# Ordering the two halves of the local-window score matmuls in the attention phase of a raw Bass attention-plus-MoE kernel

A Trainium2 kernel in raw Bass, reviewed for correctness before it was run.

## The reference

~~~python
import numpy as np
import jax
import jax.numpy as jnp
def _softmax(x, axis=-1):
    return jax.nn.softmax(x, axis=axis)
def _gelu(x):
    return jax.nn.gelu(x, approximate=True)
def _silu(x):
    return jax.nn.silu(x)
def _sigmoid(x):
    return jax.nn.sigmoid(x)
def _layernorm(x, axis=-1, eps=1e-05):
    m = jnp.mean(x, axis=axis, keepdims=True)
    v = jnp.var(x, axis=axis, keepdims=True)
    return (x - m) / jnp.sqrt(v + eps)
def _scatter_add(tgt, idx, src, axis=0):
    return tgt.at[idx].add(src)
def _segment_sum(src, seg, n):
    return jax.ops.segment_sum(src, seg, n)
kernel_name = 'mk_seq_postln_d1_jaxref_r8_0e5d3e'
def setup_inputs(seed: int=0):
    np.random.seed(seed)
    _w = jnp.asarray
    def _L0_attn_setup():
        import jax, jax.numpy as jnp
        import numpy as np
        D_MODEL = 128
        N_HEADS = 16
        LATENT_HEADS = 8
        LATENT_DIM = 64
        N_LATENTS = 64
        WINDOW = 32
        HEAD_DIM = D_MODEL // N_HEADS
        LAT_HD = LATENT_DIM // LATENT_HEADS
        B, S = (2, 512)
        def _pool_to_latents(x):
            Bx, Sx, C = x.shape
            chunk = max(1, Sx // N_LATENTS)
            return x.reshape(Bx, N_LATENTS, chunk, C).mean(axis=2)
        def _local_window_attn(Q, K, V):
            Bx, H, Sx, D = Q.shape
            W = WINDOW
            nb = Sx // W
            Qb = Q.reshape(Bx, H, nb, W, D)
            Kp = jnp.pad(K, ((0, 0), (0, 0), (W, 0), (0, 0))).reshape(Bx, H, nb + 1, W, D)
            Vp = jnp.pad(V, ((0, 0), (0, 0), (W, 0), (0, 0))).reshape(Bx, H, nb + 1, W, D)
            Kw = jnp.concatenate([Kp[:, :, :-1], Kp[:, :, 1:]], axis=3)
            Vw = jnp.concatenate([Vp[:, :, :-1], Vp[:, :, 1:]], axis=3)
            i = jnp.arange(W)[:, None]
            j = jnp.arange(2 * W)[None, :]
            base = (j > i) & (j <= i + W)
            blk0 = (jnp.arange(nb) > 0)[:, None, None] | (j >= W)[None, :, :]
            mask = base[None, :, :] & blk0
            sc = jnp.einsum('bhnid,bhnjd->bhnij', Qb, Kw) / np.sqrt(D).astype(np.float32)
            sc = jnp.where(mask[None, None], sc, -jnp.inf)
            p = jax.nn.softmax(sc, axis=-1)
            out = jnp.einsum('bhnij,bhnjd->bhnid', p, Vw)
            return out.reshape(Bx, H, Sx, D)
        key = jax.random.key(seed)
        ks = jax.random.split(key, 11)
        std = 0.02
        w = lambda k, shp: jax.random.normal(k, shp, jnp.float32) * std
        return {'x': jax.random.normal(ks[0], (B, S, D_MODEL), jnp.float32), 'wq': w(ks[1], (D_MODEL, D_MODEL)), 'wk': w(ks[2], (D_MODEL, D_MODEL)), 'wv': w(ks[3], (D_MODEL, D_MODEL)), 'wgq': w(ks[4], (D_MODEL, LATENT_DIM)), 'wgk': w(ks[5], (D_MODEL, LATENT_DIM)), 'wgv': w(ks[6], (D_MODEL, LATENT_DIM)), 'r_out_w': w(ks[7], (LATENT_DIM, D_MODEL)), 'gate_local_w': w(ks[8], (N_HEADS, HEAD_DIM)), 'gate_remote_w': w(ks[9], (N_HEADS, HEAD_DIM)), 'w_out': w(ks[10], (D_MODEL, D_MODEL))}
    _L0_attn_in = _L0_attn_setup()
    def _L0_ffn_setup():
        import jax, jax.numpy as jnp
        import numpy as np
        HIDDEN = 128
        NUM_EXPERTS = 8
        TOP_K = 2
        B, S = (2, 256)
        key = jax.random.key(seed)
        k1, k2, k3, k4, k5 = jax.random.split(key, 5)
        d, dff, E = (HIDDEN, 4 * HIDDEN, NUM_EXPERTS)
        x = jax.random.normal(k1, (B, S, d), dtype=jnp.float32)
        W1 = jax.random.normal(k2, (E, d, dff), dtype=jnp.float32) * (1.0 / np.sqrt(d))
        b1 = jax.random.normal(k3, (E, dff), dtype=jnp.float32) * 0.01
        W2 = jax.random.normal(k4, (E, dff, d), dtype=jnp.float32) * (1.0 / np.sqrt(dff))
        b2 = jax.random.normal(k5, (E, d), dtype=jnp.float32) * 0.01
        return {'x': x, 'W1': W1, 'b1': b1, 'W2': W2, 'b2': b2}
    _L0_ffn_in = _L0_ffn_setup()
    _d = {'L0_attn_x': _L0_attn_in['x'], 'L0_attn_wq': _L0_attn_in['wq'], 'L0_attn_wk': _L0_attn_in['wk'], 'L0_attn_wv': _L0_attn_in['wv'], 'L0_attn_wgq': _L0_attn_in['wgq'], 'L0_attn_wgk': _L0_attn_in['wgk'], 'L0_attn_wgv': _L0_attn_in['wgv'], 'L0_attn_r_out_w': _L0_attn_in['r_out_w'], 'L0_attn_gate_local_w': _L0_attn_in['gate_local_w'], 'L0_attn_gate_remote_w': _L0_attn_in['gate_remote_w'], 'L0_attn_w_out': _L0_attn_in['w_out'], 'L0_ffn_W1': _L0_ffn_in['W1'], 'L0_ffn_b1': _L0_ffn_in['b1'], 'L0_ffn_W2': _L0_ffn_in['W2'], 'L0_ffn_b2': _L0_ffn_in['b2']}
    _x0 = _d['L0_attn_x']
    _d['L0_attn_x'] = jax.random.normal(jax.random.fold_in(jax.random.key(seed), 1), (4, 512, 128), dtype=_x0.dtype)
    del _x0
    return _d
def reference(L0_attn_x, L0_attn_wq, L0_attn_wk, L0_attn_wv, L0_attn_wgq, L0_attn_wgk, L0_attn_wgv, L0_attn_r_out_w, L0_attn_gate_local_w, L0_attn_gate_remote_w, L0_attn_w_out, L0_ffn_W1, L0_ffn_b1, L0_ffn_W2, L0_ffn_b2):
    def _L0_attn_ref(x, wq, wk, wv, wgq, wgk, wgv, r_out_w, gate_local_w, gate_remote_w, w_out):
        import jax, jax.numpy as jnp
        import numpy as np
        D_MODEL = 128
        N_HEADS = 16
        LATENT_HEADS = 8
        LATENT_DIM = 64
        N_LATENTS = 64
        WINDOW = 32
        HEAD_DIM = D_MODEL // N_HEADS
        LAT_HD = LATENT_DIM // LATENT_HEADS
        B, S = (2, 512)
        def _pool_to_latents(x):
            Bx, Sx, C = x.shape
            chunk = max(1, Sx // N_LATENTS)
            return x.reshape(Bx, N_LATENTS, chunk, C).mean(axis=2)
        def _local_window_attn(Q, K, V):
            Bx, H, Sx, D = Q.shape
            W = WINDOW
            nb = Sx // W
            Qb = Q.reshape(Bx, H, nb, W, D)
            Kp = jnp.pad(K, ((0, 0), (0, 0), (W, 0), (0, 0))).reshape(Bx, H, nb + 1, W, D)
            Vp = jnp.pad(V, ((0, 0), (0, 0), (W, 0), (0, 0))).reshape(Bx, H, nb + 1, W, D)
            Kw = jnp.concatenate([Kp[:, :, :-1], Kp[:, :, 1:]], axis=3)
            Vw = jnp.concatenate([Vp[:, :, :-1], Vp[:, :, 1:]], axis=3)
            i = jnp.arange(W)[:, None]
            j = jnp.arange(2 * W)[None, :]
            base = (j > i) & (j <= i + W)
            blk0 = (jnp.arange(nb) > 0)[:, None, None] | (j >= W)[None, :, :]
            mask = base[None, :, :] & blk0
            sc = jnp.einsum('bhnid,bhnjd->bhnij', Qb, Kw) / np.sqrt(D).astype(np.float32)
            sc = jnp.where(mask[None, None], sc, -jnp.inf)
            p = jax.nn.softmax(sc, axis=-1)
            out = jnp.einsum('bhnij,bhnjd->bhnid', p, Vw)
            return out.reshape(Bx, H, Sx, D)
        Bx, Sx, _ = x.shape
        chunk = max(1, Sx // N_LATENTS)
        Q = (x @ wq).reshape(Bx, Sx, N_HEADS, HEAD_DIM).transpose(0, 2, 1, 3)
        K = (x @ wk).reshape(Bx, Sx, N_HEADS, HEAD_DIM).transpose(0, 2, 1, 3)
        V = (x @ wv).reshape(Bx, Sx, N_HEADS, HEAD_DIM).transpose(0, 2, 1, 3)
        local = _local_window_attn(Q, K, V)
        GQ = (x @ wgq).reshape(Bx, Sx, LATENT_HEADS, LAT_HD).transpose(0, 2, 1, 3)
        GK = _pool_to_latents(x @ wgk).reshape(Bx, N_LATENTS, LATENT_HEADS, LAT_HD).transpose(0, 2, 1, 3)
        GV = _pool_to_latents(x @ wgv).reshape(Bx, N_LATENTS, LATENT_HEADS, LAT_HD).transpose(0, 2, 1, 3)
        lsc = jnp.einsum('bhsd,bhnd->bhsn', GQ, GK) / np.sqrt(LAT_HD).astype(np.float32)
        lmask = jnp.arange(N_LATENTS)[None, :] <= (jnp.arange(Sx) // chunk)[:, None]
        lsc = jnp.where(lmask[None, None], lsc, -jnp.inf)
        lp = jax.nn.softmax(lsc, axis=-1)
        rem = jnp.einsum('bhsn,bhnd->bhsd', lp, GV)
        rem = rem.transpose(0, 2, 1, 3).reshape(Bx, Sx, LATENT_DIM) @ r_out_w
        rem = rem.reshape(Bx, Sx, N_HEADS, HEAD_DIM).transpose(0, 2, 1, 3)
        gl = jax.nn.sigmoid(jnp.einsum('bhsd,hd->bhs', Q, gate_local_w))[..., None]
        gr = jax.nn.sigmoid(jnp.einsum('bhsd,hd->bhs', Q, gate_remote_w))[..., None]
        out = gl * local + gr * rem
        out = out.transpose(0, 2, 1, 3).reshape(Bx, Sx, D_MODEL)
        return out @ w_out
    def _L0_ffn_ref(x, W1, b1, W2, b2):
        import jax, jax.numpy as jnp
        import numpy as np
        HIDDEN = 128
        NUM_EXPERTS = 8
        TOP_K = 2
        B, S = (2, 256)
        Bm, Sm, d = x.shape
        E = W1.shape[0]
        x_flat = x.reshape(-1, d)
        h = jnp.mod(x_flat[:, :TOP_K].sum(axis=1).astype(jnp.int32), E)
        sel = jnp.stack([h, jnp.mod(h + 1, E)], axis=1)
        def step(acc, params):
            e, W1e, b1e, W2e, b2e = params
            w = jnp.any(sel == e, axis=1).astype(x.dtype) / TOP_K
            y = jnp.maximum(x_flat @ W1e + b1e, 0.0) @ W2e + b2e
            return (acc + w[:, None] * y, None)
        init = jnp.zeros_like(x_flat)
        out_flat, _ = jax.lax.scan(step, init, (jnp.arange(E), W1, b1, W2, b2))
        return out_flat.reshape(Bm, Sm, d)
    x = L0_attn_x
    x = _layernorm(x + _L0_attn_ref(x, L0_attn_wq, L0_attn_wk, L0_attn_wv, L0_attn_wgq, L0_attn_wgk, L0_attn_wgv, L0_attn_r_out_w, L0_attn_gate_local_w, L0_attn_gate_remote_w, L0_attn_w_out), axis=-1)
    x = _layernorm(x + _L0_ffn_ref(x, L0_ffn_W1, L0_ffn_b1, L0_ffn_W2, L0_ffn_b2), axis=-1)
    return x
_drawn_inputs = setup_inputs
def setup_inputs(seed=0):
    import zlib
    import numpy as np
    out = dict(_drawn_inputs(seed))
    spreads = {}
    factors = {'L0_attn_wq': 8.0,
     'L0_attn_wk': 7.371,
     'L0_attn_wv': 3.114,
     'L0_attn_wgq': 8.0,
     'L0_attn_wgk': 8.0,
     'L0_attn_wgv': 7.367,
     'L0_attn_r_out_w': 7.57,
     'L0_attn_gate_local_w': 8.0,
     'L0_attn_gate_remote_w': 8.0,
     'L0_attn_w_out': 2.752,
     'L0_ffn_b1': 8.0,
     'L0_ffn_b2': 8.0}
    for name, (base, spread) in spreads.items():
        noise = np.random.default_rng([zlib.crc32(name.encode()), seed]).standard_normal(out[name].shape)
        drawn = base * np.exp(spread * noise) if base else spread * noise
        out[name] = jnp.asarray(drawn.astype(out[name].dtype))
    for name, factor in factors.items():
        out[name] = (out[name] * factor).astype(out[name].dtype)
    return out
~~~

## The kernel before

This version failed with a data race:

~~~text
PsumBankConflict: PSUM bank conflict (core 0): PE WRITE(bS0) and the earlier PE WRITE(bS0) both use PSUM bank 0, partitions 0-31, and nothing orders them: the earlier instruction is PE instruction #23 and engine PE is only synchronized with PE instructions through #6. PSUM collision: two Tensor Engine matmuls from different row tiles (stationary operands at SBUF partitions 0 and 32, tiling mode 32x32) write the same PSUM bank quadrant (partitions 0-31 and 0-31) without ordering. The PE array runs different row tiles of one tiling mode concurrently; on trn2 this is NRT error 1004 (PSUM_COLLISION) at 4 or more fp32 columns per matmul and silently wrong sums at 1-2 columns. Order the two with a semaphore wait, or put them on different banks. (neuron-cc's scheduler fences such pairs, in a pass concourse does not run; Tile serializes the accesses to each PSUM bank.)
Prior Instruction I-3081 :  PE Matmult wait:S[pj_free]>=3 out=[dt.float32@bS0_set:[[512, 32], [1, 256]]] in=[dt.float32@Kx_set:[[4352, 32], [544, 4], [1, 64]], dt.float32@QT_set:[[1024, 32], [1, 32]]] start_tensor_calc=True stop_tensor_calc=False tile_size=(32, 32) tile_position=(0, 0) 
Current Instruction I-3092 :  PE Matmult out=[dt.float32@bS0_set+256:[[512, 32], [1, 256]]] in=[dt.float32@Kx_set+139264:[[4352, 32], [544, 4], [1, 64]], dt.float32@QT_set+32768:[[1024, 32], [1, 32]]] start_tensor_calc=False stop_tensor_calc=True tile_size=(32, 32) tile_position=(32, 0) 
~~~

Parts that the change does not touch are left out, as marked.

~~~python
from contextlib import ExitStack
import concourse.bass as bass
from concourse import mybir
ALU = mybir.AluOpType
ACT = mybir.ActivationFunctionType
AX = mybir.AxisListType
F32 = mybir.dt.float32
BF16 = mybir.dt.bfloat16
I32 = mybir.dt.int32
U32 = mybir.dt.uint32
P = 128
NEG = -1.0e30
ROUND = 12582912.0
def bass_windowed_latent_attention_hash_moe(
    nc, x, wq, wk, wv, wgq, wgk, wgv, r_out_w, gate_l, gate_r, w_out, W1, b1, W2, b2, out, seg,
):
    NB, S, D = x.shape
    H, HD = gate_l.shape
    LD = wgq.shape[1]
    LH = LD // HD
    W = 32
    NL = 64
    CH = S // NL
    E, _, F = W1.shape
    FC = F // P
    KT_ = S // P
    T = NB * KT_
    BLK = P // W
    HP = H // 2
    LP = LH // 2
    PW = 2 * HD + 2
    SCALE = float(HD) ** -0.5
    EPS = 1e-5
    SEG = seg.shape[0] // E
    BA = FC // 2
    RING = 4
    XW = D + 1
    with ExitStack() as ctx:
        def sb(name, shape, dt=F32):
            return ctx.enter_context(nc.sbuf_tensor(name, shape, dt))
        def bank(name, dt=F32):
            return ctx.enter_context(nc.psum_tensor(name, [P, 512], dt))
        def sem(name):
            return ctx.enter_context(nc.semaphore(name))
        x_tok = sb("x_tok", [P, T, D])
        wq_s, wk_s, wv_s, wout_s = (sb(n, [P, P]) for n in ("wq_s", "wk_s", "wv_s", "wout_s"))
        wgq_s, wgk_s = (sb(n, [P, P]) for n in ("wgq_s", "wgk_s"))
        wgv_s = sb("wgv_s", [P, LD])
        rout_s = sb("rout_s", [P, P])
        gcol = sb("gcol", [P, 2])
        ident = sb("ident", [P, P])
        warm = sb("warm", [1, 1])
        half = sb("half", [P, 2])
        blk16 = sb("blk16", [P, H])
        slot4 = sb("slot4", [P, 4])
        gmat = sb("gmat", [P, 2 * H])
        sel_l = sb("sel_l", [P, P], BF16)
        neg_l = sb("neg_l", [P, 2, 2 * W], BF16)
        sel_r = sb("sel_r", [P, P], BF16)
        neg_r = sb("neg_r", [P, KT_, NL], BF16)
        xT = sb("xT", [P, 2, W + S])
        KT = sb("KT", [P, 2, S])
        QT = sb("QT", [P, 2, S])
        Kx = sb("Kx", [P, 2, 4, W + S])
        xp = sb("xp", [P, 2, NL])
        GQT = sb("GQT", [P, 2, S])
        GKs = sb("GKs", [P, 2, NL])
        GKx = sb("GKx", [P, 2, LH, NL])
        GVx = sb("GVx", [P, 2, LP, PW])
        gex = sb("gex", [P, 2, KT_, 2 * H])
        gat = sb("gat", [P, 2, KT_, 2 * H])
        Vx = sb("Vx", [P, 2, BLK, HP, PW])
        Pr = sb("Pr", [P, 2, 3, 512])
        PTs = sb("PTs", [P, 3, 4, P])
        mx = sb("mx", [P, 3, 8])
        rs = sb("rs", [P, 2, HP + LP, 2])
        grs = sb("grs", [P, 2, H])
        loc = sb("loc", [P, 2, D])
        rem = sb("rem", [P, 2, P])
        remT = sb("remT", [P, P])
        att0 = sb("att0", [P, D])
        att = sb("att", [P, D])
        attT = sb("attT", [P, P])
        y = sb("y", [P, 2, D])
        st = sb("st", [P, 2, 6])
        mv = sb("mv", [P, 2, 2])
        rstd = sb("rstd", [P, 2, 1])
        x1 = sb("x1", [P, T, XW])
        before = sb("before", [P, P], BF16)
        ones = sb("ones", [P, P], BF16)
        eint = sb("eint", [P, 2 * E], I32)
        efl = sb("efl", [P, 2 * E])
        tsum = sb("tsum", [P, KT_])
        near = sb("near", [P, KT_])
        off = sb("off", [P, KT_])
        over = sb("over", [P, KT_])
        frac = sb("frac", [P, KT_])
        onehot = sb("onehot", [P, KT_, E], BF16)
        ranks = sb("ranks", [P, KT_ + 1, E])
        nextrow = sb("nextrow", [P, E])
        cand = sb("cand", [P, KT_, E])
        posf = sb("posf", [P, KT_])
        pos = sb("pos", [P, T], U32)
        padrows = sb("padrows", [P, XW])
        Z = E
        tiles = sb("tiles", [1, 4, Z + E + 1])
        tail_table = sb("tail_table", [1, E], I32)
        tile_table = sb("tile_table", [1, E + 1], I32)
        w1_s = sb("w1_s", [P, E, F])
        w2_s = sb("w2_s", [P, E, FC, D])
        b1r = sb("b1r", [E * FC, P])
        b1c = sb("b1c", [P, E * FC])
        b2r = sb("b2r", [P, E, D])
        b2s = sb("b2s", [P, E, D])
        xs = sb("xs", [P, XW])
        xk = sb("xk", [P, RING * XW])
        xsT = sb("xsT", [P, P])
        ha = sb("ha", [P, FC, P])
        hb = sb("hb", [P, FC, P])
        ysum = sb("ysum", [P, D])
        y2 = sb("y2", [P, D])
        st2 = sb("st2", [P, 6])
        mv2 = sb("mv2", [P, 2])
        rstd2 = sb("rstd2", [P, 1])
        yo = sb("yo", [P, D])
        idx = sb("idx", [P, 1], U32)
        bS = [bank(f"bS{j}") for j in range(3)]
        bT = [bank(f"bT{j}") for j in range(2)]
        bV = bank("bV")
        bJ = bank("bJ")
        bL = bank("bL")
        rT, rM, aT, wO = (bL[:, i * P:(i + 1) * P] for i in range(4))
        bA, bB, bX, bY, bC = bS[0], bS[1], bS[2], bV, bT[0]
        x_in = [sem(f"x_in{b}") for b in range(NB)]
        wk_in, wq_in, wgq_in, wg_in, wv_in, wo_in, g_in = (
            sem(n) for n in ("wk_in", "wq_in", "wgq_in", "wg_in", "wv_in", "wo_in", "g_in"))
        gmat_ok = sem("gmat_ok")
        ident_ok = sem("ident_ok")
        heads_ok = sem("heads_ok")
        masks_ok = sem("masks_ok")
        vconst_ok = sem("vconst_ok")
        pj_ready = sem("pj_ready")
        pj_free = sem("pj_free")
        kx_done = sem("kx_done")
        gk_done = sem("gk_done")
        xp_done = sem("xp_done")
        gat_done = sem("gat_done")
        scores = sem("scores")
        shifted = sem("shifted")
        exped = sem("exped")
        turned = sem("turned")
        turned_out = sem("turned_out")
        pv_done = sem("pv_done")
        normed = sem("normed")
        remT_up = sem("remT_up")
        remT_out = sem("remT_out")
        rem_up = sem("rem_up")
        gated = sem("gated")
        attT_up = sem("attT_up")
        attT_out = sem("attT_out")
        proj_up = sem("proj_up")
        summed = sem("summed")
        stats = sem("stats")
        ln_done = sem("ln_done")
        rstd_ok = sem("rstd_ok")
        dve_step = sem("dve_step")
        pool_step = sem("pool_step")
        stored = sem("stored")
        marked = sem("marked")
        placed = sem("placed")
        scattered = sem("scattered")
        pad_ok = sem("pad_ok")
        padded = sem("padded")
        tails_ok = sem("tails_ok")
        table_ok = sem("table_ok")
        f_in = sem("f_in")
        b_in = sem("b_in")
        b2_in = sem("b2_in")
        b2_ok = sem("b2_ok")
        tile_in = sem("tile_in")
        kept = sem("kept")
        xT_up = sem("xT_up")
        xT_out = sem("xT_out")
        up_a = sem("up_a")
        up_b = sem("up_b")
        relu_a = sem("relu_a")
        relu_b = sem("relu_b")
        down = sem("down")
        biased = sem("biased")
        y_ok = sem("y_ok")
        bn1 = sem("bn1")
        bn2 = sem("bn2")
        yo_ok = sem("yo_ok")
        out_in = sem("out_in")
        rs1 = sem("rs1")
        rs2 = sem("rs2")
        idx_ok = sem("idx_ok")
        chunks = [range(b * KT_, (b + 1) * KT_) for b in range(NB - 1)] + [range(T - KT_, T - 2), range(T - 2, T)]
        def others(t):
            b, k = divmod(t, KT_)
            u = []
            if b + 1 < NB:
                u += {0: [("xT", b + 1), ("K", b + 1)], 1: [("Q", b + 1), ("GQ", b + 1)], 2: [("G", b + 1)], 3: []}[k]
            if k == 0 and 2 <= b <= NB:
                u.append(("R", b - 2))
            if t == T + 2:
                u.append(("R", NB - 1))
            if t == 2:
                u.append(("B", 0))
            return u
        first_uses = [(n, 0) for n in ("xT", "K", "Q")]
        early_uses = [(n, 0) for n in ("GQ", "G")]
        pj = {}
        for use in (first_uses + [("V", 0)] + early_uses + others(0)
                    + [u for t in range(1, T + 3) for u in [("V", t)] * (t < T) + others(t)] + [("R", NB)]):
            pj[use] = len(pj)
        early_bank = {("K", 0): bT[0], ("Q", 0): bT[1], ("GQ", 0): bV, ("G", 0): bL}
        block = ctx.enter_context(nc.Block())
        def load_table(eng, tab, entries, ready, most):
            eng.wait_ge(ready, 1)
            return [eng.value_load(tab[0:1, i:i + 1], min_val=0, max_val=most) for i in entries]
        def expand(eng, dst, src, mask, n):
            return eng.tensor_tensor(
                dst, src.unsqueeze(1).to_broadcast([src.shape[0], n, src.shape[1]]),
                mask.unsqueeze(2).to_broadcast([src.shape[0], n, src.shape[1]]), ALU.mult)
        def ahead(eng, *sems, by=1):
            for s in sems:
                eng.sem_inc(s, by)
        @block.sync
        def _(sp):
            xr = x.rearrange("b (k p) d -> b p k d", p=P)
            def load_x(b):
                sp.dma_start(x_tok[:, b * KT_:(b + 1) * KT_, :], xr[b]).then_inc(x_in[b], 16)
            load_x(0)
            for dst, src, s in ((wv_s[:], wv, wv_in), (wgq_s[:, 0:LD], wgq, wgq_in),
                                (gcol[:, 0:1], gate_l.rearrange("h (d a) -> (h d) a", a=1), g_in),
                                (gcol[:, 1:2], gate_r.rearrange("h (d a) -> (h d) a", a=1), g_in),
                                (wgk_s[:, 0:LD], wgk, wg_in), (wgv_s[:], wgv, wg_in),
                                (rout_s[0:LD, :], r_out_w, wo_in), (wout_s[:], w_out, wo_in)):
                sp.dma_start(dst, src).then_inc(s, 16)
            load_x(1)
            sp.dma_start(b1r[:], b1.rearrange("e (c p) -> (e c) p", p=P)).then_inc(b_in, 16)
            for b in range(2, NB):
                load_x(b)
            sp.wait_ge(pad_ok, 1)
            sp.dma_start(seg.rearrange("(e s) w -> s e w", e=E)[0:P, :, :],
                         padrows[:].unsqueeze(1).to_broadcast([P, E, XW])).then_inc(padded, 16)
            for b in range(NB):
                sp.wait_ge(x_in[b], 16)
            sp.dma_start(b2r[:].rearrange("p e d -> p (e d)"),
                         b2.rearrange("e d -> (e d)").partition_broadcast(P)).then_inc(b2_in, 16)
            sp.dma_start(w1_s[:], W1.rearrange("e p f -> p e f")).then_inc(f_in, 16)
            sp.dma_start(w2_s[:], W2.rearrange("e (c p) d -> p e c d", p=P)).then_inc(f_in, 16)
            tail = load_table(sp, tail_table, [0], tails_ok, E * SEG - P)
            first = [0] + load_table(sp, tile_table, [1], table_ok, T + E)
            sp.wait_ge(scattered, 16 * T)
            def load(row, k):
                sp.dma_start(xs[:], seg[bass.ds(row, P), :]).then_inc(tile_in, 16)
                sp.dma_start(xk[:, bass.ds((k % RING) * XW, XW)], seg[bass.ds(row, P), :]).then_inc(kept, 16)
            for e in range(E):
                if e > 0:
                    tail += load_table(sp, tail_table, [e], tails_ok, E * SEG - P)
                    first += load_table(sp, tile_table, [e + 1], table_ok, T + E)
                with sp.Fori(first[e], first[e + 1]) as k:
                    sp.wait_ge(xT_up, k + 1)
                    sp.wait_ge(idx_ok, k + 1)
                    i = nc.s_assert_within(k - first[e], 0, T - 1,
                                           skip_runtime_bounds_check_because="a group has at most all T tiles")
                    load(nc.s_assert_within(tail[e] - i * P, 0, E * SEG - P,
                                            skip_runtime_bounds_check_because="rows of no token precede a group's"), k)
            sp.wait_ge(xT_up, first[E] + 1)
            sp.dma_start(xs[:], seg[(E - 1) * SEG:(E - 1) * SEG + P, :]).then_inc(tile_in, 16)
        @block.gpsimd
        def _(pool):
            count = [0]
            def link(ins):
                count[0] += 1
                ins.then_inc(pool_step, 1)
                pool.wait_ge(pool_step, count[0])
            def keep(v, base, pattern, mult, fill=0.0):
                link(nc.gpsimd.affine_select(out=v, in_=v, compare_op=ALU.is_ge, fill=fill, base=base,
                                             pattern=pattern, channel_multiplier=mult))
            link(nc.gpsimd.memset(ident[:], 0.0))
            nc.gpsimd.affine_select(out=ident[:], in_=ident[:], compare_op=ALU.not_equal, fill=1.0, base=0,
                                    pattern=[[-1, P]], channel_multiplier=1).then_inc(ident_ok, 1)
            nc.gpsimd.memset(half[:, 0:1], -0.5)
            nc.gpsimd.memset(half[:, 1:2], EPS)
            link(nc.gpsimd.memset(blk16[:], 1.0))
            keep(blk16[:], 0, [[-HD, H]], 1)
            keep(blk16[:], HD - 1, [[HD, H]], -1)
            link(nc.gpsimd.tensor_tensor(slot4[:], blk16[:, 0:4], blk16[:, 4:8], ALU.add))
            link(nc.gpsimd.tensor_tensor(slot4[:], slot4[:], blk16[:, 8:12], ALU.add))
            nc.gpsimd.tensor_tensor(slot4[:], slot4[:], blk16[:, 12:16], ALU.add).then_inc(heads_ok, 1)
            nc.gpsimd.memset(sel_l[:], 0.0)
# ... lines 295 to 337 left out
            def layernorm(t):
                q = t % 2
                pool.wait_ge(stats, t + 1)
                link(nc.gpsimd.tensor_scalar(rstd[:, q, :], mv[:, q, 1:2], EPS, None, ALU.add))
                ins = nc.gpsimd.tensor_tensor(rstd[:, q, :], rstd[:, q, :], half[:, 0:1], ALU.pow)
                if t == T - 1:
                    ins.then_inc(rstd_ok, 1)
# ... lines 345 to 387 left out
            for e in range(E):
                with pool.Fori(first[e], first[e + 1]) as k:
                    pool.wait_ge(bn2, k + 1)
                    nc.gpsimd.tensor_tensor(rstd2[:], mv2[:, 1:2], half[:, 1:2], ALU.add).then_inc(rs1, 1)
                    pool.wait_ge(rs1, k + 1 + RING)
                    nc.gpsimd.tensor_tensor(rstd2[:], rstd2[:], half[:, 0:1], ALU.pow).then_inc(rs2, 1)
                    pool.wait_ge(out_in, k * 16 + 32)
                    nc.gpsimd.tensor_copy(idx[:], xk[:, bass.ds((k % RING) * XW + D, 1)].bitcast(U32)).then_inc(idx_ok, 1)
# ... lines 396 to 402 left out
        def _(act):
            act.dma_start(wk_s[:], wk).then_inc(wk_in, 16)
            act.dma_start(wq_s[:], wq).then_inc(wq_in, 16)
            def take(use):
# ... lines 407 to 425 left out
                elif kind == "V":
                    if n >= 2:
                        act.wait_ge(pv_done, 3 * (n - 1))
                    for c in range(2):
                        h = slice(64 * c, 64 * c + 64)
                        i = nc.scalar.copy(Vx[h, q, :, :, c * HD:(c + 1) * HD],
                                           bJ[h, 0:BLK * D // 2].rearrange("p (n a d) -> p n a d", n=BLK, d=HD))
                else:
                    nc.scalar.mul(GKs[:, q, :], src[:, 0:NL], 1.0 / CH)
                    for c in range(2):
# ... lines 436 to 458 left out
            for t in range(T + 3):
# ... lines 460 to 465 left out
                if t < T:
                    take(("V", t))
                    for use in early_uses if t == 0 else []:
                        take(use)
                    exp(t, 0)
# ... lines 471 to 497 left out
        def _(dve):
# ... lines 499 to 509 left out
            for c in range(2):
                h = slice(64 * c, 64 * c + 64)
                nc.vector.memset(Vx[h, :, :, :, 2 * HD + c:2 * HD + c + 1], 1.0)
                last = nc.vector.memset(GVx[h, :, :, 2 * HD + c:2 * HD + c + 1], 1.0)
            last.then_inc(vconst_ok, 1)
            def pooled(b):
                dve.wait_ge(pj_free, pj[("xT", b)] + 1)
# ... lines 517 to 523 left out
            def shift(t, j):
                u = 3 * t + j
                dve.wait_ge(scores, u + 1)
                s = bS[j][:].rearrange("p (h k) -> p h k", h=8)
                link(nc.vector.tensor_reduce(mx[:, j, :], s, AX.X, ALU.max))
# ... lines 529 to 604 left out
            def count_tiles():
# ... lines 606 to 613 left out
                while d <= E:
                    link(nc.vector.tensor_tensor(dst[:, Z:], src[:, Z:], src[:, Z - d:Z + E + 1 - d], ALU.add))
                    src, dst, d = dst, (tiles[:, 2, :] if dst is m else m), 2 * d
                nc.vector.tensor_copy(tile_table[:], src[:, Z:]).then_inc(table_ok, 1)
            pooled(0)
# ... lines 619 to 643 left out
                if 2 <= t < T + 2:
                    gate(t - 2)
                if t == T + 1:
                    mark(NB - 1)
                if k == 0 and 2 <= b <= NB:
                    place(b - 2)
            place(NB - 1)
            dve.wait_ge(rstd_ok, 1)
            q = (T - 1) % 2
            nc.vector.tensor_scalar(x1[:, T - 1, 0:D], y[:, q, :], mv[:, q, 0:1], rstd[:, q, :],
                                    ALU.subtract, ALU.mult).then_inc(ln_done, 1)
            mark(NB)
            place(NB)
            count_tiles()
            dve.wait_ge(b2_ok, 2)
            ahead(dve, xT_out, relu_b, biased, y_ok)
            ahead(dve, yo_ok, by=RING - 1)
            for v in (y2[:], mv2[:], rstd2[:]):
                link(nc.vector.memset(v, 0.0))
            first = [0] + load_table(dve, tile_table, range(1, E + 1), table_ok, T + E)
            def column_copy(k):
                dve.wait_ge(xT_up, k + 2)
                dve.wait_ge(up_b, k + 1)
                nc.vector.tensor_copy(xsT[:], bX[:, 0:P]).then_inc(xT_out, 1)
            def finish(k):
                dve.wait_ge(rs2, k + RING)
                dve.wait_ge(out_in, k * 16 + 16)
                nc.vector.tensor_scalar(yo[:], y2[:], mv2[:, 0:1], rstd2[:, 0:1],
                                        ALU.subtract, ALU.mult).then_inc(yo_ok, 1)
            column_copy(0)
            for e in range(E):
                a = (e + 1) % E
                with dve.Fori(first[e], first[e + 1]) as k:
                    dve.wait_ge(up_b, k + 2)
                    dve.wait_ge(down, k + 1)
                    for c in range(BA, FC):
                        nc.vector.tensor_scalar(hb[:, c, :], bC[:, c * P:(c + 1) * P], b1c[:, a * FC + c:a * FC + c + 1],
                                                0.0, ALU.add, ALU.max).then_inc(relu_b, 1)
                    column_copy(k + 1)
                    finish(k)
                    dve.wait_ge(down, k + 2)
                    nc.vector.tensor_tensor(ysum[:], bY[:, 0:D], b2s[:, e, :], ALU.add).then_inc(biased, 1)
                    dve.wait_ge(biased, k + 2)
                    dve.wait_ge(kept, k * 16 + 16)
                    nc.vector.scalar_tensor_tensor(y2[:], ysum[:], 0.5, xk[:, bass.ds((k % RING) * XW, D)],
                                                   ALU.mult, ALU.add).then_inc(y_ok, 1)
                    dve.wait_ge(y_ok, k + 2)
                    nc.vector.bn_stats(st2[:], y2[:]).then_inc(bn1, 1)
                    dve.wait_ge(table_ok, 1)
                    dve.wait_ge(bn1, k + 1)
                    nc.vector.bn_aggr(mv2[:], st2[:]).then_inc(bn2, 1)
            finish(first[E])
        @block.tensor
        def _(pe):
            mm = nc.tensor.matmul
            def half_heads(w, c):
                return w[:].rearrange("p (a c d) -> p a c d", c=2, d=HD)[:, :, c, :]
            def fill(use):
                kind, n = use
                if use in early_bank:
                    pe.wait_ge(pj_free, pj[("xT", 0)] + 1)
                elif use == ("V", 0):
                    pe.wait_ge(pj_free, pj[("xT", 0)] + 1)
                elif pj[use] >= 1:
                    pe.wait_ge(pj_free, pj[use])
                q = n % 2
                dst = early_bank.get(use, bJ)
                if kind == "xT":
                    pe.wait_ge(x_in[n], 16)
                    for i in range(KT_):
                        last = nc.tensor.transpose(bJ[:, i * P:(i + 1) * P], x_tok[:, n * KT_ + i, :], ident[:])
                elif kind == "K":
                    if n == 0:
                        pe.wait_ge(wk_in, 16)
                    last = mm(dst[:], wk_s[:], xT[:, q, W:], start=True, stop=True)
                elif kind == "Q":
                    if n == 0:
                        pe.wait_ge(wq_in, 16)
                    last = mm(dst[:], wq_s[:], xT[:, q, W:], start=True, stop=True)
                elif kind == "GQ":
                    if n == 0:
                        pe.wait_ge(wgq_in, 16)
                    last = mm(dst[:], wgq_s[:], xT[:, q, W:], start=True, stop=True)
                elif kind == "B":
                    pe.wait_ge(b_in, 16)
                    last = nc.tensor.transpose(bJ[:, 0:E * FC], b1r[:], ident[0:E * FC, 0:E * FC])
                elif kind == "R":
                    pe.wait_ge(marked, n + 1)
                    m = len(chunks[n])
                    oh = onehot[:].rearrange("p k e -> p (k e)")
                    mm(bJ[:, 0:m * E], before[:], oh[:, 0:m * E], start=True, stop=False, skip_group_check=True)
                    for i in range(1, m + 1):
                        last = mm(bJ[:, i * E:(m + 1) * E], ones[:], oh[:, 0:(m + 1 - i) * E], start=False,
                                  stop=(i == m), skip_group_check=True)
                elif kind == "G":
                    pe.wait_ge(xp_done, n + 1)
                    if n == 0:
                        pe.wait_ge(wg_in, 32)
                        pe.wait_ge(gmat_ok, 2)
                        pe.wait_ge(pj_free, pj[("Q", 0)] + 1)
                    mm(dst[:, 0:NL], wgk_s[:], xp[:, q, :], start=True, stop=True)
                    for r in range(BLK):
                        mm(dst[r * W:(r + 1) * W, NL:NL + LD // 2], xp[:, q, (r % 2) * W:(r % 2 + 1) * W],
                           half_heads(wgv_s, r // 2), start=True, stop=True)
                    for i in range(KT_):
                        last = mm(dst[:, P + i * 2 * H:P + (i + 1) * 2 * H], QT[:, q, i * P:(i + 1) * P], gmat[:],
                                  start=True, stop=True)
                else:
                    b, k = divmod(n, KT_)
                    for i in range(BLK):
                        o = k * P + i * W
                        for r in range(BLK):
                            w = o + (r % 2) * W
                            last = mm(bJ[r * W:(r + 1) * W, i * D // 2:(i + 1) * D // 2], xT[:, b % 2, w:w + W],
                                      half_heads(wv_s, r // 2), start=True, stop=True)
                last.then_inc(pj_ready, 1)
            def free_scores(t, j):
                if t >= 1:
                    pe.wait_ge(shifted, 3 * t + j - 2)
            def mask(t, j):
                if t == 0 and j != 1:
                    pe.wait_ge(masks_ok, 1 + j // 2)
                k = t % KT_
                if j < 2:
                    sel, neg = sel_l, neg_l[:, 1 if k == 0 else 0, :]
                else:
                    sel, neg = sel_r, neg_r[:, k, :]
                mm(bS[j][:], sel[:], neg.unsqueeze(1).to_broadcast([P, 8, 2 * W]),
                   start=(j == 2), stop=False, skip_group_check=True)
            def score_rows(t, half):
                b, k = divmod(t, KT_)
                q = b % 2
                if t <= 1 and half == 0:
                    pe.wait_ge(kx_done, t + 1)
                    pe.wait_ge(pj_free, pj[("Q", 0)] + 1)
                elif k == 0 and half == 0:
                    pe.wait_ge(kx_done, b + 2)
                    pe.wait_ge(pj_free, pj[("Q", b)] + 1)
                for i in range(BLK):
                    o = k * P + i * W
                    for j in range(2):
                        g = 2 * j + half
                        last = mm(bS[j][i * W:(i + 1) * W, half * 256:(half + 1) * 256],
                                  QT[g * W:(g + 1) * W, q, o:o + W], Kx[g * W:(g + 1) * W, q, :, o:o + 2 * W],
                                  start=(half == 0), stop=(half == 1), skip_group_check=True)
                if half == 1:
                    last.then_inc(scores, 2)
            def score_latent(t):
                b, k = divmod(t, KT_)
                if k == 0:
                    pe.wait_ge(gk_done, b + 1)
                mm(bS[2][:], GQT[:, b % 2, k * P:(k + 1) * P], GKx[:, b % 2, :, :].rearrange("p h n -> p (h n)"),
                   start=False, stop=True, skip_group_check=True).then_inc(scores, 1)
            def turn(t, j):
                u = 3 * t + j
                pe.wait_ge(exped, u + 1)
                if u >= 2:
                    pe.wait_ge(turned_out, u - 1)
                for c in range(4):
                    last = nc.tensor.transpose(bT[u % 2][:, c * P:(c + 1) * P], Pr[:, t % 2, j, c * P:(c + 1) * P], ident[:])
                last.then_inc(turned, 1)
            def weigh(t, j):
                u, q = 3 * t + j, t % 2
                pe.wait_ge(turned_out, u + 1)
                if j == 0:
                    pe.wait_ge(pj_free, pj[("V", t)] + 1)
                    if t >= 1:
                        pe.wait_ge(normed, t)
                for c in range(4):
                    a = 4 * j + c
                    if j < 2:
                        for i in range(BLK):
                            last = mm(bV[i * W:(i + 1) * W, a * PW:(a + 1) * PW], PTs[:, j, c, i * W:(i + 1) * W],
                                      Vx[:, q, i, a, :], start=True, stop=True)
                    else:
                        last = mm(bV[:, a * PW:(a + 1) * PW], PTs[:, j, c, :], GVx[:, (t // KT_) % 2, c, :],
                                  start=True, stop=True)
                last.then_inc(pv_done, 1)
            pe.wait_ge(ident_ok, 1)
            pe.wait_ge(vconst_ok, 1)
            for use in first_uses:
                fill(use)
            for t in range(T + 3):
                for j in range(2):
                    if 1 <= t <= T:
                        turn(t - 1, j)
                if t >= 3:
                    pe.wait_ge(gated, t - 2)
                    nc.tensor.transpose(aT, att[:], ident[:]).then_inc(attT_up, 1)
                if t < T:
                    if t == 0:
                        pe.wait_ge(wv_in, 16)
                    fill(("V", t))
                    free_scores(t, 1)
                    score_rows(t, 0)
                    mask(t, 0)
                    mask(t, 1)
                    score_rows(t, 1)
                    for use in early_uses if t == 0 else []:
                        fill(use)
                if 1 <= t <= T:
                    weigh(t - 1, 0)
                    weigh(t - 1, 1)
                if t >= 3:
                    pe.wait_ge(attT_out, t - 2)
                    mm(wO, attT[:], wout_s[:], start=True, stop=True).then_inc(proj_up, 1)
                if 1 <= t <= T:
                    turn(t - 1, 2)
                if t < T:
                    free_scores(t, 2)
                    mask(t, 2)
                    score_latent(t)
                if 2 <= t < T + 2:
                    pe.wait_ge(normed, t - 1)
                    if t >= 3:
                        pe.wait_ge(summed, t - 2)
                    nc.tensor.transpose(rT, rem[:, t % 2, :], ident[:]).then_inc(remT_up, 1)
                for use in others(t)[0:1]:
                    fill(use)
                if 1 <= t <= T:
                    weigh(t - 1, 2)
                if 2 <= t < T + 2:
                    if t == 2:
                        pe.wait_ge(wo_in, 32)
                    pe.wait_ge(remT_out, t - 1)
                    mm(rM, remT[:], rout_s[:], start=True, stop=True).then_inc(rem_up, 1)
                for use in others(t)[1:]:
                    fill(use)
            fill(("R", NB))
            pe.wait_ge(f_in, 32)
            ahead(pe, xT_up, up_b, down)
            first = [0] + load_table(pe, tile_table, range(1, E + 1), table_ok, T + E)
            def columns(k):
                pe.wait_ge(tile_in, (k + 1) * 16)
                pe.wait_ge(xT_out, k + 1)
                nc.tensor.transpose(bX[:, 0:P], xs[:, 0:D], ident[:]).then_inc(xT_up, 1)
            columns(0)
            for e in range(E):
                a = (e + 1) % E
                with pe.Fori(first[e], first[e + 1]) as k:
                    pe.wait_ge(xT_out, k + 2)
                    pe.wait_ge(relu_a, k * (FC + BA) + 1)
                    for c in range(FC):
                        last = mm(bA[:, c * P:(c + 1) * P], w1_s[:, e, c * P:(c + 1) * P], xsT[:], start=True, stop=True)
                    last.then_inc(up_a, 1)
                    pe.wait_ge(relu_b, k * (FC - BA) + 1)
                    for c in range(FC):
                        last = mm((bB if c < BA else bC)[:, c * P:(c + 1) * P], w1_s[:, a, c * P:(c + 1) * P], xsT[:], start=True, stop=True)
                    last.then_inc(up_b, 1)
                    pe.wait_ge(biased, k + 1)
                    for c in range(FC):
                        pe.wait_ge(relu_a, k * (FC + BA) + c + 2)
                        mm(bY[:, 0:D], ha[:, c, :], w2_s[:, e, c, :], start=(c == 0), stop=False)
                    columns(k + 1)
                    for c in range(FC):
                        if c < BA:
                            pe.wait_ge(relu_a, k * (FC + BA) + FC + c + 2)
                        else:
                            pe.wait_ge(relu_b, k * (FC - BA) + c - BA + 2)
                        last = mm(bY[:, 0:D], hb[:, c, :], w2_s[:, a, c, :], start=False, stop=(c == FC - 1))
                    last.then_inc(down, 1)
_INS = ["L0_attn_x", "L0_attn_wq", "L0_attn_wk", "L0_attn_wv", "L0_attn_wgq", "L0_attn_wgk", "L0_attn_wgv",
        "L0_attn_r_out_w", "L0_attn_gate_local_w", "L0_attn_gate_remote_w", "L0_attn_w_out",
        "L0_ffn_W1", "L0_ffn_b1", "L0_ffn_W2", "L0_ffn_b2"]
def kernel(**inputs):
    import numpy as _np
    import concourse.bacc as _bacc
    from concourse import mybir as _mybir
    from concourse.bass_utils import run_bass_kernel_spmd as _run
    nc = _bacc.Bacc("TRN2", target_bir_lowering=False, num_devices=1)
    arrays, args = {}, []
    for name in _INS:
        a = _np.ascontiguousarray(inputs[name])
        arrays[f"in_{name}"] = a
        args.append(nc.dram_tensor(f"in_{name}", a.shape, _mybir.dt.from_np(a.dtype), kind="ExternalInput").ap())
    shape = inputs["L0_attn_x"].shape
    args.append(nc.dram_tensor("out0", shape, F32, kind="ExternalOutput").ap())
    n = shape[0] * shape[1]
    experts = inputs["L0_ffn_W1"].shape[0]
    args.append(nc.dram_tensor("groups", (experts * (n + P), P + 1), F32, kind="Internal").ap())
    bass_windowed_latent_attention_hash_moe(nc, *args)
    r = _run(nc, [arrays], core_ids=[0])
    return r.results[0]["out0"]
~~~

## The change

The local scores for 16 heads go into two PSUM banks, each filled by two 32-row groups of the PE array. Group 2j supplies the left 256 columns of `bS[j]` and group 2j+1 the right 256, with a full-array mask matmul between them. The change gives the first half's last matmul an increment on a new semaphore, `half_done`. The PE waits for it before issuing the second half, so within a trip matmuls of different row groups never write one bank quadrant unordered.

~~~diff
--- before.py
+++ after.py
@@ -145,8 +145,9 @@
         gk_done = sem("gk_done")
         xp_done = sem("xp_done")
         gat_done = sem("gat_done")
         scores = sem("scores")
+        half_done = sem("half_done")
         shifted = sem("shifted")
         exped = sem("exped")
         turned = sem("turned")
         turned_out = sem("turned_out")
@@ -785,10 +786,9 @@
                         g = 2 * j + half
                         last = mm(bS[j][i * W:(i + 1) * W, half * 256:(half + 1) * 256],
                                   QT[g * W:(g + 1) * W, q, o:o + W], Kx[g * W:(g + 1) * W, q, :, o:o + 2 * W],
                                   start=(half == 0), stop=(half == 1), skip_group_check=True)
-                if half == 1:
-                    last.then_inc(scores, 2)
+                last.then_inc(*((scores, 2) if half == 1 else (half_done, 1)))
             def score_latent(t):
                 b, k = divmod(t, KT_)
                 if k == 0:
                     pe.wait_ge(gk_done, b + 1)
@@ -837,8 +837,9 @@
                     free_scores(t, 1)
                     score_rows(t, 0)
                     mask(t, 0)
                     mask(t, 1)
+                    pe.wait_ge(half_done, t + 1)
                     score_rows(t, 1)
                     for use in early_uses if t == 0 else []:
                         fill(use)
                 if 1 <= t <= T:
~~~

## The check

The check is the build for the chip, then a run in the instruction-level simulator with its race detector on. The run must end, and the outputs must be finite and agree with the reference within bounds. The ways it can end:

A. it passes
B. a data race: two accesses to the same memory (SBUF, PSUM or DRAM) that nothing orders, a PSUM bank conflict among them
C. a semaphore race: a wait that different increments can meet, or an increment or clear that is not ordered with a wait and can change what the wait sees
D. deadlock or hang: instructions wait on each other for ever, whether the build finds the cycle, the simulator stops, or the run times out
E. NaN or inf turns up in an output or on the way
F. wrong values: finite, but they differ from the reference by more than the check allows
G. a read of memory that was never written or still holds another tile's data, or an access out of bounds
H. the build refuses the kernel: no space, an operand or instruction that the hardware rules do not allow, or a check of the builder such as low-precision accumulation
I. the chip stops the program with an error

## The review, before the run

**Row tiles on bS[0] and bS[1], within a trip.** `g = 2 * j + half` gives half 0 row tile 0 on `bS[0]` and 64 on `bS[1]`. Half 1 uses 32 on `bS[0]` and 96 on `bS[1]`. Inside one half each bank sees one row tile, and the four `i` write four different quadrants. The only same-mode clash within a trip is half 0 against half 1, which is the reported pair.

The last matmul of half 0 (i=3, j=1) now increments `half_done`, and `pe.wait_ge(half_done, t + 1)` precedes half 1. The increment sits on one row tile (64) and must also cover row tile 0. The Trainium skill's TensorE page says matmuls start and complete in program order. The tool also reports PE progress as one instruction number ("through #6"). At t=0, V takes #7–#22 and half 0 takes #23–#30, so the wait moves the known point to #30, past #23.

**Masks.** The masks (#31, #32) run in 128x128 mode and are not covered by the new wait. In the failing run #32 wrote `bS[1]` after #24, a 32x32 matmul at row 64, and nothing was reported. The message restricts the conflict to "different row tiles of one tiling mode". Mask against half 1 is likewise a cross-mode pair.

**Across trips.** Half 1 of t-1 (row 32) and half 0 of t (row 0) share `bS[0]`. `free_scores(t, 1)` waits `shifted >= 3t - 1`, which is two shifts of trip t-1. Shift (t-1, 1) waits `scores >= 3(t-1)+2`, which half 1 supplies with its increment of 2. PE → DVE → PE therefore orders the pair and keeps DVE's bank reads clear of the rewrite. At t=1 the wait is 2, as it should be.

**Counts.** `half_done` rises once per t for T=16 trips, from PE only, and the wait is t+1. The increment is issued before the wait and depends on nothing after it, so there is no new cycle. `scores` still rises 2+1 per trip. About 73 semaphores are named, below the 256 on the core, of which some are reserved.

**Written-bits.** Half 0 uses `start=True`. The skill's PSUM page says this clears the bits of the whole 2 KiB bank on the written quadrants. The four `i` clear all four. The mask with `start=False` then adds on columns 0–255 and overwrites 256–511, and half 1 adds there. The stale right half from the last trip is not accumulated. The new wait does not alter this order.

**Layout.** Bank j, half, slot gives head 8j + 4·half + slot, matching `slot4` (p//8 mod 4) and the pairs 2a, 2a+1 that `turn` and `weigh` use. The output is [32, 256] against a moving [32, 4, 64].

**Other row-tiled matmuls.** V, `weigh` and G have M=32 but K=128, so they have one row tile. The `B` transpose has K=32 at row 0 only. The MoE phase uses full tiles in the reused banks. No second pair of the reported kind exists.

**bL, shared by four regions.** aT, wO, rT and rM are serialized by `attT_out`, `summed`, `remT_out` and `gated`. The early G use is behind later `pj_free` waits.

**Buffers and loops.** Vx reuse waits `pv_done` 3(n-1). Kx and QT are double-buffered, and a K or Q fill two batches on follows the old reads in PE order. In MoE, `relu_a` at 6k+1 and `relu_b` at 2k+1 agree with FC=4 and BA=2, given one credit each. The `relu_b` credit is visible; the `relu_a` one is in omitted ACT code.

**Build.** `then_inc(*(...))` unpacks to the same two-argument form used elsewhere.

**Least trust.** The failing run stopped at t=0, so everything after the first half-1 matmul is untested by that run. That includes the later part of the pipeline and the routing. The half/mask/half accumulation deserves the most doubt there, but it follows the documented bit rule.

A 0.76, B 0.09, C 0.02, D 0.03, E 0.02, F 0.04, G 0.02, H 0.01, I 0.01

Forecast: A

## The result

The version passed the check. It also gave the right result on a Trainium2 chip.

## Why

**The reported pair.** The only difference between the two versions is `half_done`, and the version without it failed on one pair. That pair was the first half-0 matmul on `bS[0]` (row tile 0) against the first half-1 matmul on `bS[0]` (row tile 32). Counting PE engine instructions from #1 at t=0: four xT transposes, K and Q make #1–#6, and V makes #7–#22. Half 0 makes #23–#30, and the two masks make #31 and #32. The message named #23, with PE known only through #6.

Now `last.then_inc(*((scores, 2) if half == 1 else (half_done, 1)))` puts an increment on #30. `pe.wait_ge(half_done, t + 1)` stands before `score_rows(t, 1)`. The wait moves the known point past #23.

**One increment for two row tiles.** #30 belongs to row tile 64, on `bS[1]`, while the clash on `bS[0]` involves row tile 0. This suffices only because PE matmuls complete in issue order, so #30 done means #23–#29 done. The detector accepted it.

**The count.** Each of the 16 trips adds one and waits for t+1, and only PE increments. The increment is issued before the wait and needs nothing after it, so no cycle can form. A wait for `t` would hold nothing at t=0. An increment on every half-0 matmul would add eight per trip, and the wait would open early (neither run).

**Keeping `scores` separate.** The first two shifts of trip t wait for `scores` of 3t+1 and 3t+2. Half 1 raises `scores` by 2 in one step, so DVE cannot read either bank before both halves are in. Had half 0 and half 1 each added 1, the total per trip would be unchanged. But `shift(t, 0)` could then read `bS[0]` while PE still wrote it (not run).

**From one trip to the next.** `half_done` does not order half 1 of trip t-1 (row 32) before half 0 of trip t (row 0). `free_scores(t, 1)` does, with `shifted >= 3t - 1`. The shift of bank 1 in trip t-1 waits for `scores >= 3(t-1) + 2`, which half 1 supplies. This assumes that each shift adds one, in order of j, on lines left out. A wait one lower would still put PE behind half 1, since `scores` steps by 2. By itself it would no longer put the rewrite of `bS[1]` behind DVE's read of it, though `turn(t - 1, 1)` waits on `exped` earlier in the trip and may still do so through lines left out (not run).

**The sums.** Half 0 has `start=(half == 0)` and covers all four quadrants through `i`, so the bank's written-bits are cleared there. The mask, with `start=False`, then adds on the left columns and overwrites the stale right columns. Half 1 adds on the right. Starting half 1 with `start=True` would clear those bits and overwrite the mask on the right (not run). The wait leaves the order of writes alone.

**What the evidence does not settle.** The masks (#31, #32) still have no wait against half 0, nor half 1 against the masks. The failing run passed over #31 after #23 on the same bank, and this version passed too. Both agree with the message's words "of one tiling mode". They do not prove that pairs of different modes are safe everywhere. No run shows the smallest wait that would do.

## On a chip

A simulator pass leaves open whether the full-array masks can overlap the 32x32 matmuls on the PE array, since no wait separates them; this version did give the right result on a Trainium2 chip. The ground for leaving them without one is the tool message, which describes the collision as one between row tiles of one tiling mode. That matmuls start and complete in program order, as the Trainium skill's TensorE page states, supports the single increment on #30 but does not by itself rule out overlap: the pair that failed was issued in order too.

## The review in hindsight

The forecast was right. The deciding step was "The increment sits on one row tile (64) and must also cover row tile 0", closed with completion in program order and with the instruction count: "the wait moves the known point to #30, past #23."

The other necessary step was to see that the new semaphore covers only pairs within a trip. The review then looked for the order between trips and found it in `free_scores(t, 1)` and the `scores` increment of 2.

On the masks it used the failing run well. #32 had followed #24 on `bS[1]` without a report, so a mask after half 0 was not the next fault to expect. Half 1 after a mask rested on the message's wording alone. It left the accumulation after the first half-1 matmul as its main doubt, which was fair, since the failing run had stopped there.

## What to carry to other kernels

When a wait is added for a PSUM conflict between row tiles, list every pair of row tiles of one tiling mode that writes one bank quadrant, within a trip and from one trip to the next, and name the wait or explicit drain that orders each. An increment on the last matmul of a group covers the whole group, since PE matmuls complete in program order. Give the new order its own semaphore where the old one tells another engine that the bank is complete, and check that `start` flags and write order stay as they were.
